# A change to a kernel

A Trainium2 kernel in Tile for eight cores. Each change is traced through the code before it is run; then its result is given, and at the end why.

## The inputs

From the reference program:

~~~python
kernel_name = 'mk_adj_ffn_d2_adj_256_33987d'
~~~

The reference program's inputs, by name, type and shape, before any split over the cores:

~~~text
x: bfloat16 [64, 256, 256]
adj: bfloat16 [64, 256, 256]
L0_gnn_theta: bfloat16 [256, 256]
L0_gnn_W_h: bfloat16 [256, 256]
L0_gnn_W_t: bfloat16 [256, 256]
L0_gnn_b_t: bfloat16 [256]
L0_ffn_W_ih: bfloat16 [1024, 256]
L0_ffn_W_hh: bfloat16 [1024, 256]
L0_ffn_b_ih: bfloat16 [1024]
L0_ffn_b_hh: bfloat16 [1024]
L0_ffn_W_lin: bfloat16 [2, 256]
L0_ffn_b_lin: bfloat16 [2]
L0_ffn_fw_att: bfloat16 [1, 256]
L0_ffn_bw_att: bfloat16 [1, 256]
L1_gnn_W: bfloat16 [256, 256]
L1_gnn_b: bfloat16 [256]
L1_ffn_Wt: bfloat16 [1024, 256]
L1_ffn_bt: bfloat16 [1024]
L1_ffn_sl_cvx: bfloat16 [1024, 8]
L1_ffn_of_cvx: bfloat16 [1024, 8]
L1_ffn_sl_ccv: bfloat16 [1024, 8]
L1_ffn_of_ccv: bfloat16 [1024, 8]
L1_ffn_alpha: bfloat16 [1024]
L1_ffn_Wc: bfloat16 [256, 1024]
L1_ffn_bc: bfloat16 [1024]
L1_ffn_Wg: bfloat16 [256, 1024]
L1_ffn_bg: bfloat16 [1024]
L1_ffn_Wd: bfloat16 [1024, 256]
L1_ffn_bd: bfloat16 [256]
~~~

## The kernel

This version passes the check below. Parts that the changes do not touch are left out, as marked.

~~~python
import concourse.bass as bass
import concourse.tile as tile
from concourse import mybir
from concourse.masks import make_identity
BF = mybir.dt.bfloat16
F32 = mybir.dt.float32
AF = mybir.ActivationFunctionType
OP = mybir.AluOpType
AX = mybir.AxisListType
PSUM = bass.MemoryType.PSUM
DRAM = bass.MemoryType.DRAM
NB = 8
N = 256
T = NB * N
NT = T // 512
HC = 1024
BIG = 1.0e30
def input_shard_spec():
    ax = ("core_a", "core_b", "hbm")
    return {"x": (ax, None, None), "adj": (ax, None, None)}
def kernel(tc, ins, outs):
    nc = tc.nc
    out = outs[0]
    V, S, PE, G, SY = nc.vector, nc.scalar, nc.tensor, nc.gpsimd, nc.sync
    with tc.tile_pool(name="keep", bufs=1) as keep, tc.tile_pool(
        name="dram", bufs=1, space=DRAM
    ) as dram:
        ident = keep.tile([128, 128], BF, name="ident")
        make_identity(nc, ident[:])
        ones = keep.tile([128, 128], BF, name="ones")
        V.memset(ones[:], 1.0)
        n256 = keep.tile([128, 128], BF, name="n256")
        V.memset(n256[:], -1.0 / 256.0)
        c256 = keep.tile([128, 1], BF, name="c256")
        V.memset(c256[:], 1.0 / 256.0)
        mhalf = keep.tile([128, 16], F32, name="mhalf")
        V.memset(mhalf[:], -0.5)
        nident = keep.tile([128, 128], BF, name="nident")
        V.tensor_scalar(nident[:], ident[:], -1.0, None, OP.mult)
        cdiag = keep.tile([128, 128], BF, name="cdiag")
        V.tensor_tensor(cdiag[:], ident[:], n256[:], OP.add)
        dsel = keep.tile([128, 129], BF, name="dsel")
        V.memset(dsel[:], 0.0)
        V.tensor_copy(dsel[:, 0:128], ident[:])
        V.tensor_tensor(dsel[:, 1:129], dsel[:, 1:129], ident[:], OP.subtract)
        dselq = keep.tile([128, 33], BF, name="dselq")
        for j in range(4):
            V.tensor_copy(dselq[32 * j:32 * j + 32, :], dsel[32 * j:32 * j + 32, 32 * j:32 * j + 33])
        for j in range(1, 4):
            V.tensor_copy(dselq[32 * j:32 * j + 32, 0:1], ident[32 * j:32 * j + 32, 32 * j:32 * j + 1])
        xnT = keep.tile([128, 2, T], BF, name="xnT")
        cst = keep.tile([128, 8], F32, name="cst")
        ap_ = keep.tile([128, 8, 16], F32, name="ap_")
        lo_ = keep.tile([128, 8, 16], F32, name="lo_")
        hi_ = keep.tile([128, 8, 16], F32, name="hi_")
        wd = keep.tile([128, 8, 128], F32, name="wd")
        w2f = keep.tile([128, 8, 128], F32, name="w2f")
        wb = keep.tile([128, 3, 256], F32, name="wb")
        w0 = keep.tile([128, 8], F32, name="w0")
        def colload(pool, name, nm, k, eng=None):
            raw = pool.tile([128, k], BF, name=nm + "_r")
            with nc.allow_non_contiguous_dma(reason="small vector"):
                (eng or G).dma_start(raw[:], ins[name].rearrange("(k p) -> p k", p=128))
            t = pool.tile([128, k], F32, name=nm)
            V.tensor_copy(t[:], raw[:])
            return t
        def rsqrt(dst, src):
            G.tensor_tensor(dst, src, mhalf[:, 0:src.shape[-1]], OP.pow)
        with tc.tile_pool(name="res", bufs=1) as res:
            xT = res.tile([128, 2, T], F32, name="xT")
            adjT = res.tile([128, NB, 2, N], BF, name="adjT")
            disB = res.tile([128, T], BF, name="disB")
            discol = res.tile([128, 16], F32, name="discol")
            W1c = res.tile([128, 2, 256], BF, name="W1c")
            b1tb = res.tile([128, 2, NB], F32, name="b1tb")
            tb = res.tile([128, 2, NB], F32, name="tb")
            with tc.tile_pool(name="lw", bufs=1) as lw, tc.tile_pool(name="pw", bufs=3) as aw:
                wihT = lw.tile([128, 2, 1024], BF, name="wihT")
                whhT = lw.tile([128, 2, 1024], BF, name="whhT")
                brow = lw.tile([2, 1024], BF, name="brow")
                xnat = lw.tile([128, 16, 256], BF, name="xnat")
                anat = lw.tile([128, 16, 256], BF, name="anat")
                Fa = lw.tile([128, 16, 256], BF, name="Fa")
                xr = ins["x"].rearrange("b (h p) d -> p (b h) d", p=128)
                ar = ins["adj"].rearrange("b (h p) d -> p (b h) d", p=128)
                for i in range(4):
                    SY.dma_start(xnat[:, 4 * i:4 * i + 4, :], xr[:, 4 * i:4 * i + 4, :])
                for i in range(4):
                    S.dma_start(anat[:, 4 * i:4 * i + 4, :], ar[:, 4 * i:4 * i + 4, :])
                Wcat = lw.tile([128, 2, 3, 256], BF, name="Wcat")
                for q, nm in enumerate(("theta", "W_h", "W_t")):
                    SY.dma_start(Wcat[:, :, q, :], ins["L0_gnn_" + nm].rearrange("(k p) e -> p k e", p=128))
                btr = lw.tile([1, 256], BF, name="btr")
                SY.dma_start(btr[:], ins["L0_gnn_b_t"][:].unsqueeze(0))
                raws = []
                for nm in ("W_ih", "W_hh"):
                    raw = lw.tile([128, 8, 256], BF, name="raw" + nm)
                    SY.dma_start(raw[:], ins["L0_ffn_" + nm].rearrange("(g p) d -> p g d", p=128))
                    raws.append(raw)
                SY.dma_start(brow[0:1, :], ins["L0_ffn_b_ih"][:].unsqueeze(0))
                SY.dma_start(brow[1:2, :], ins["L0_ffn_b_hh"][:].unsqueeze(0))
                W1 = lw.tile([128, 2, 256], BF, name="W1")
                SY.dma_start(W1[:], ins["L1_gnn_W"].rearrange("(k p) e -> p k e", p=128))
                ncol = lw.tile([128, 16], F32, name="ncol")
                mv = lw.tile([128, 2, 16, 2], F32, name="mv")
                rs = lw.tile([128, 2, 16], F32, name="rs")
                def transpose2(dst, src, tps, eng):
                    tp = tps.tile([128, 2, 256], BF, name="tp")
                    for h in range(2):
                        for k in range(2):
                            PE.transpose(tp[:, k, h * 128:(h + 1) * 128], src(h, k), ident[:])
                    if eng is S:
                        S.activation(dst, tp[:], AF.Copy)
                    else:
                        eng.tensor_copy(dst, tp[:])
                def ln_nat(src, tiles, xout):
                    n = len(tiles)
                    st = aw.tile([128, n, 6], F32, name="st")
                    vt = aw.tile([128, n], F32, name="vt")
                    rt = aw.tile([128, n], F32, name="rt")
                    mt = aw.tile([128, n, 2], F32, name="mt")
                    for a, i in enumerate(tiles):
                        yield "V", 0.34
                        V.bn_stats(st[:, a, :], src[:, i, :])
                    for a, i in enumerate(tiles):
                        yield "V", 0.08
                        V.bn_aggr(mt[:, a, :], st[:, a, :])
                    yield "V", 0.07
                    V.tensor_scalar(vt[:], mt[:, :, 1], 1e-5, None, OP.add)
                    yield "G", 1.0
                    rsqrt(rt[:], vt[:])
                    xn = aw.tile([128, n, 256], BF, name="xn")
                    for a, i in enumerate(tiles):
                        yield "V", 0.26
                        V.tensor_scalar(xn[:, a, :], src[:, i, :], mt[:, a, 0:1], rt[:, a:a + 1], OP.subtract, OP.mult)
                    xout.append(xn)
                def gnn0(h, wk, batch):
                    todo = []
                    def fin(pb, u, ex):
                        yield "V", 0.2
                        V.tensor_scalar(ex, ex, -1.0, None, OP.add)
                        yield "V", 0.34
                        V.tensor_tensor(u, u, ex, OP.max)
                        xv_ = xnat[:].rearrange("p (b h) d -> p h b d", h=2)[:, h, 2 * pb:2 * pb + 2, :]
                        yield "V", 0.34
                        V.tensor_tensor(xv_, xv_, u.rearrange("p (b d) -> p b d", b=2), OP.add)
                    if batch:
                        ua = lw.tile([128, 4, 512], BF, name="ua")
                        ea = lw.tile([128, 4, 512], BF, name="ea")
                    for pb in range(4):
                        pt = {}
                        for nm, q in (("het", 1), ("gt", 2)):
                            ps = wk.tile([128, 2, 256], F32, name="wk")
                            first = True
                            for bb in range(2):
                                i = 2 * (2 * pb + bb) + h
                                for k in range(2):
                                    yield "P", 0.11
                                    PE.matmul(ps[:, bb, :], xnT[:, k, i * 128:(i + 1) * 128], Wcat[:, k, q, :], start=first, stop=(q == 1 and k == 1), skip_group_check=True)
                                    first = False
                                if q == 2:
                                    yield "P", 0.11
                                    PE.matmul(ps[:, bb, :], ones[0:1, :], btr[:], start=False, stop=True, skip_group_check=True)
                            dst = aw.tile([128, 512], BF, name=nm)
                            yield "A", 0.57
                            S.activation(dst[:], ps[:].rearrange("p b d -> p (b d)"), AF.Copy if q == 1 else AF.Tanh, scale=1.0 if q == 1 else 0.5)
                            pt[nm] = dst
                        het, gate = pt["het"], pt["gt"]
                        ps = wk.tile([128, 2, 256], F32, name="wk")
                        first = True
                        for bb in range(2):
                            b = 2 * pb + bb
                            for j in range(2):
                                yield "P", 0.11
                                PE.matmul(ps[:, bb, :], adjT[:, b, j, h * 128:(h + 1) * 128], Fa[:, 2 * b + j, :], start=first, stop=(j == 1), skip_group_check=True)
                                first = False
                        if batch:
                            u, ex = ua[:, pb, :], ea[:, pb, :]
                        else:
                            u = aw.tile([128, 512], BF, name="u")[:]
                            ex = aw.tile([128, 512], BF, name="ex")[:]
                        yield "V", 0.2
                        V.tensor_scalar(gate[:], gate[:], 0.5, 0.5, OP.mult, OP.add)
                        for bb in range(2):
                            i = 2 * (2 * pb + bb) + h
                            yield "V", 0.33
                            V.scalar_tensor_tensor(u[:, bb * 256:(bb + 1) * 256], ps[:, bb, :], ncol[:, i:i + 1], het[:, bb * 256:(bb + 1) * 256], OP.mult, OP.subtract)
                        yield "V", 0.34
                        V.tensor_tensor(u, u, gate[:], OP.mult)
# ... lines 190 to 192 left out
                        V.tensor_scalar(ex, u, 0.0, None, OP.min)
                        if batch:
                            todo.append((pb, u, ex))
                        else:
                            yield "A", 0.57
                            S.activation(ex, ex, AF.Exp)
                            yield from fin(pb, u, ex)
                            yield from ln1(h, pb, wk)
                    if batch:
                        yield "A", 1.9
                        S.activation(ea[:], ea[:], AF.Exp)
                        for a in todo:
                            yield from fin(*a)
                            yield from ln1(h, a[0], wk)
                def ln1(h, pb, wk):
                    xo = []
                    yield from ln_nat(xnat, [2 * (2 * pb + bb) + h for bb in range(2)], xo)
                    tp = wk.tile([128, 2, 256], BF, name="wk")
                    for bb in range(2):
                        for k in range(2):
                            yield "P", 0.1
                            PE.transpose(tp[:, k, bb * 128:(bb + 1) * 128], xo[0][:, bb, k * 128:(k + 1) * 128], ident[:])
                    dst = x1nT[:].rearrange("p k (b h t) -> p k h b t", h=2, b=NB)[:, :, h, 2 * pb:2 * pb + 2, :]
                    if h:
                        for k in range(2):
                            yield "V", 0.34
                            V.tensor_copy(dst[:, k], tp[:, k].rearrange("p (b t) -> p b t", b=2))
                    else:
                        yield "A", 0.57
                        S.activation(dst, tp[:].rearrange("p k (b t) -> p k b t", b=2), AF.Copy)
                def run(gen):
                    for _ in gen:
                        pass
                x1nT = lw.tile([128, 2, T], BF, name="x1nT")
                with tc.tile_pool(name="aps", bufs=2, space=PSUM) as tps, tc.tile_pool(name="awk", bufs=6, space=PSUM) as wk:
                    acol = lw.tile([128, 16], F32, name="acol")
                    for q in range(4):
                        xo = []
                        run(ln_nat(xnat, list(range(4 * q, 4 * q + 4)), xo))
                        xn = xo[0]
                        for i in range(2):
                            a = 4 * q + 2 * i
                            transpose2(xnT[:, :, a * 128:(a + 2) * 128], lambda h, k: xn[:, 2 * i + h, k * 128:(k + 1) * 128], tps, S)
                    for b in range(NB):
                        for h in range(2):
                            junk = aw.tile([128, 256], BF, name="junk")
                            S.activation(junk[:], anat[:, 2 * b + h, :], AF.Abs, accum_out=acol[:, 2 * b + h:2 * b + h + 1])
                        tp = tps.tile([128, 2, 256], BF, name="tp")
                        for h in range(2):
                            for j in range(2):
                                PE.transpose(tp[:, j, h * 128:(h + 1) * 128], anat[:, 2 * b + h, j * 128:(j + 1) * 128], ident[:])
                        V.tensor_copy(adjT[:, b], tp[:])
                        if b % 4 == 3:
                            sl = slice(2 * b - 6, 2 * b + 2)
                            V.tensor_scalar(acol[:, sl], acol[:, sl], 1e-6, None, OP.add)
                            rsqrt(ncol[:, sl], acol[:, sl])
                    for raw, dst in zip(raws, (wihT, whhT)):
                        for g2 in range(4):
                            transpose2(dst[:, :, g2 * 256:(g2 + 1) * 256], lambda h, k: raw[:, 2 * g2 + h, k * 128:(k + 1) * 128], tps, V if g2 % 2 else S)
                    for i in range(16):
                        ps = wk.tile([128, 256], F32, name="wk")
                        for k in range(2):
                            PE.matmul(ps[:], xnT[:, k, i * 128:(i + 1) * 128], Wcat[:, k, 0, :], start=(k == 0), stop=(k == 1))
                        S.activation(Fa[:, i, :], ps[:], AF.Copy, scale=ncol[:, i:i + 1])
                    run(gnn0(0, wk, False))
                hs = lw.tile([128, N, 2, NB], BF, name="hs")
                with tc.tile_pool(name="lps", bufs=2, space=PSUM) as lps, tc.tile_pool(
                    name="lwk", bufs=1, space=PSUM
                ) as wk, tc.tile_pool(name="lcp", bufs=1, space=PSUM) as lcp, tc.tile_pool(
                    name="lt", bufs=3
                ) as lt, tc.tile_pool(name="c", bufs=1) as pc, tc.tile_pool(name="cw", bufs=2) as cw:
                    xv = x1nT[:].rearrange("p k (b t) -> p k t b", b=NB)
                    SG = 16
                    cc2 = lcp.tile([128, 2, 16, 2], F32, name="cc2")
                    V.memset(cc2[:], 0.0)
                    d0 = [pc.tile([128, 16, 2], F32, name=f"d0_{i}") for i in range(2)]
                    d1 = [pc.tile([128, 16, 2], F32, name=f"d1_{i}") for i in range(2)]
                    for i in range(2):
                        V.memset(d0[i][:], 0.0)
                    def row2(nm):
                        r = pc.tile([128, 2], BF, name=nm + "r")
                        with nc.allow_non_contiguous_dma(reason="small vector"):
                            SY.dma_start(r[:], ins["L0_ffn_" + nm].rearrange("o (k p) -> p (o k)", p=128))
                        return r
                    fwr, bwr = row2("fw_att"), row2("bw_att")
                    wl = pc.tile([128, 2, 2], BF, name="wl")
                    with nc.allow_non_contiguous_dma(reason="small matrix"):
                        for k in range(2):
                            SY.dma_start(wl[:, k, :], ins["L0_ffn_W_lin"][:, k * 128:(k + 1) * 128].rearrange("l p -> p l"))
                    bl = pc.tile([128, 2], BF, name="bl")
                    SY.dma_start(bl[:], ins["L0_ffn_b_lin"][:].unsqueeze(0).broadcast_to([128, 2]))
                    b1r = pc.tile([128, 2], BF, name="b1r")
                    with nc.allow_non_contiguous_dma(reason="small vector"):
                        SY.dma_start(b1r[:], ins["L1_gnn_b"].rearrange("(k p) -> p k", p=128))
                    wtb = pc.tile([128, 8, 256], BF, name="wtb")
                    SY.dma_start(wtb[:], ins["L1_ffn_Wt"].rearrange("(g p) d -> p g d", p=128))
                    cols = {}
                    for nm in ("alpha", "bt"):
                        cols[nm] = pc.tile([128, 8], BF, name=nm + "_r")
                        with nc.allow_non_contiguous_dma(reason="small vector"):
                            SY.dma_start(cols[nm][:], ins["L1_ffn_" + nm].rearrange("(k p) -> p k", p=128))
                    slof = {}
                    for nm in ("cvx", "ccv"):
                        for pre in ("sl_", "of_"):
                            slof[pre + nm] = pc.tile([128, 8, 8], BF, name="r" + pre + nm)
                            SY.dma_start(slof[pre + nm][:], ins["L1_ffn_" + pre + nm].rearrange("(g p) e -> p g e", p=128))
                    def residual():
                        for b in range(NB):
                            tp = wk.tile([128, 2, 256], BF, name="wk")
                            for h in range(2):
                                for k in range(2):
                                    yield "P", 0.1
                                    PE.transpose(tp[:, k, h * 128:(h + 1) * 128], xnat[:, 2 * b + h, k * 128:(k + 1) * 128], ident[:])
                            for k in range(2):
                                yield "V", 0.34
                                V.tensor_copy(xT[:, k, b * 256:(b + 1) * 256], tp[:, k])
                    def gnn1_consts():
                        cp = wk.tile([128, 16], F32, name="wk")
# ... lines 311 to 317 left out
                        dgc = pc.tile([128, 16], F32, name="dgc")
                        zc = pc.tile([128, 16], F32, name="zc")
# ... lines 320 to 330 left out
                        for j in range(NT):
                            ps = wk.tile([128, 512], F32, name="wk")
                            dgm = cw.tile([128, 4, 128], BF, name="dgm")
# ... lines 334 to 342 left out
                        ps = wk.tile([128, 2, 256], F32, name="wk")
# ... lines 344 to 352 left out
                    fw = pc.tile([128, 2], F32, name="fw")
                    bw = pc.tile([128, 2], F32, name="bw")
                    fb = pc.tile([128, 2], F32, name="fb")
                    nfw = pc.tile([128, 2], F32, name="nfw")
                    bd1 = pc.tile([128, 1], F32, name="bd1")
                    b1 = pc.tile([128, 2], F32, name="b1")
                    CTS = (64, 64, 64, 32, 16, 16)
                    scm = {}
                    for CT in sorted(set(CTS)):
                        scm[CT] = pc.tile([128, NB, CT], BF, name=f"scm{CT}")
# ... lines 363 to 378 left out
                    def mix(t1, CT):
# ... lines 380 to 383 left out
                        ps = wk.tile([128, n], F32, name="wk")
# ... lines 385 to 390 left out
                        mask = cw.tile([128, CT, NB], BF, name="mask")
                        yield "V", 0.07 + n * 0.001
                        V.tensor_scalar(mask[:].rearrange("p t b -> p (t b)"), ps[:], bd1[:, 0:1], 0.0, OP.add, OP.is_gt)
                        for k in range(2):
                            w = cw.tile([128, NB, CT], F32, name=f"w{k}")
# ... lines 396 to 400 left out
                            m2 = cw.tile([128, CT, NB], BF, name=f"m2{k}")
                            yield "V", 0.2
                            V.tensor_scalar(m2[:], mask[:], nfw[:, k:k + 1], 2.0, OP.mult, OP.add)
                            m3 = cw.tile([128, NB, CT], F32, name=f"m3{k}")
                            yield en, n * 0.002
                            E.tensor_tensor(m3[:].rearrange("p b t -> p t b"), m2[:], hs[:, tsl, k, :], OP.mult)
                            inc = cw.tile([128, NB, CT], F32, name=f"inc{k}")
# ... lines 408 to 415 left out
                    def hull():
# ... lines 417 to 426 left out
                        bt = pc.tile([128, 8], F32, name="bt")
                        yield "V", 0.1
                        V.tensor_copy(bt[:], cols["bt"][:])
                        sp = pc.tile([128, 2, 8], F32, name="sp")
# ... lines 431 to 433 left out
                        jlt = pc.tile([128, 8, 8], F32, name="jlt")
# ... lines 435 to 438 left out
                        k0 = pc.tile([128, 2, 8], F32, name="k0")
                        for q, nm in ((0, "cvx"), (1, "ccv")):
                            ab = []
                            for pre in ("sl_", "of_"):
                                d_ = pc.tile([128, 8, 8], F32, name="s" + pre + nm)
# ... lines 444 to 447 left out
                            tmp = pc.tile([128, 8, 8], F32, name="tmpl")
# ... lines 449 to 453 left out
                            dead = pc.tile([128, 8, 8], F32, name="dead")
                            M = 4
                            for g in range(0, 8, M):
                                gs = slice(g, g + M)
                                def t64(nm_):
                                    return pc.tile([128, M, 8, 8], F32, name=nm_)
# ... lines 460 to 506 left out
                            rb = pc.tile([128, 8, 8], BF, name="rb")
# ... lines 508 to 511 left out
                            live = pc.tile([128, 8, 8], F32, name="live")
# ... lines 513 to 519 left out
                        c0 = pc.tile([128, 8, 16], F32, name="c0")
# ... lines 521 to 530 left out
                        def __init__(self, gens):
                            self.gens = list(gens)
                            self.cur = None
                            self.pend = None
                        def peek(self, t):
                            while self.pend is None:
                                if self.cur is None:
                                    k = next((i for i, (r, _) in enumerate(self.gens) if r <= t), None)
                                    if k is None:
                                        return None
                                    self.cur = self.gens.pop(k)[1]
                                self.pend = next(self.cur, None)
                                if self.pend is None:
                                    self.cur = None
                            return self.pend
# ... lines 546 to 563 left out
                        def drain(self, t):
                            while self.unit(t, 1e9) is not None:
                                pass
                    def xproj(t0, banks):
                        banks["fo"] = lps.tile([128, 2, SG, 16], F32, name="pfo")
                        banks["g"] = lps.tile([128, SG, 16], F32, name="pg")
                        banks["i"] = lps.tile([128, SG, 16], F32, name="pi")
# ... lines 571 to 581 left out
                    def flat(ap):
                        return ap.rearrange("p a b -> p (a b)")
# ... lines 584 to 592 left out
                    ET = mybir.EngineType
                    with tc.manual_schedule(engines={ET.PE, ET.Activation, ET.DVE}):
# ... lines 595 to 598 left out
                        for t in range(N):
# ... lines 600 to 611 left out
                            def rec(ps, gts):
                                if t == 0:
                                    return
                                for gi, g in enumerate(gts):
                                    gs = slice(g * 128, (g + 1) * 128)
                                    for k in range(2):
                                        PE.matmul(ps[:, gi * 8:(gi + 1) * 8], whhT[:, k, gs], hs[:, t - 1, k, :], start=False, stop=(k == 1), skip_group_check=True)
                            rec(pfo[:, 0, s_], (2, 3))
                            sf = lt.tile([128, 16], F32, name="sf")
# ... lines 621 to 626 left out
                            so = lt.tile([128, 16], F32, name="so")
# ... lines 628 to 630 left out
                            th = lt.tile([128, 16], F32, name="lth")
                            S.activation(th[:], cur[:, :, 1], AF.Tanh)
                            V.tensor_tensor(hs[:, t].rearrange("p k b -> p (k b)"), so[:], th[:], OP.mult)
                            if nxg is not None:
                                for _ in range(2):
                                    next(nxg, None)
                            if t + 1 < N:
                                e = early.unit(t, 0.5)
                                if e is None:
                                    e = main.unit(t, 0.5)
                                if e != "V":
# ... lines 642 to 645 left out
                    for k in range(2):
                        V.tensor_scalar(tb[:, k, :], carry[k], bw[:, k:k + 1], None, OP.mult)
                        V.tensor_scalar(b1tb[:, k, :], tb[:, k, :], b1[:, k:k + 1], None, OP.add)
            x3 = keep.tile([128, 2, T], BF, name="x3")
            xdr = dram.tile([128, 2, T], BF, name="xdr")
            XQ = keep.tile([128, 8, 512], BF, name="XQ")
            with tc.tile_pool(name="ew", bufs=2) as ew, tc.tile_pool(name="eps", bufs=1, space=PSUM) as eps:
                def center_sq(src, var):
                    ce = eps.tile([128, 2, 512], F32, name="ce", bufs=2)
                    for k in range(2):
                        for q in range(2):
                            PE.matmul(ce[:, k, :], (cdiag if q == k else n256)[:], src[:, q, :], start=(q == 0), stop=(q == 1))
                    sq = ew.tile([128, 2, 512], BF, name="sq")
                    S.activation(sq[:], ce[:], AF.Square)
                    vp = eps.tile([128, 4], F32, name="vp")
                    for i in range(4):
                        for k in range(2):
                            PE.matmul(vp[:, i:i + 1], sq[:, k, i * 128:(i + 1) * 128], c256[:], start=(i == 0 and k == 0), stop=(k == 1), skip_group_check=True)
                    V.tensor_scalar(var, vp[:], 1e-5, None, OP.add)
                    return ce
                for j in range(NT):
                    js = slice(j * 512, (j + 1) * 512)
                    xb = ew.tile([128, 2, 512], BF, name="xb")
                    for k in range(2):
                        for bb in range(2):
                            b = 2 * j + bb
                            V.tensor_scalar(xb[:, k, bb * 256:(bb + 1) * 256], xT[:, k, b * 256:(b + 1) * 256], tb[:, k, b:b + 1], None, OP.add)
                    vt = ew.tile([128, 4], F32, name="vt")
                    center_sq(xb[:], vt[:])
                    sc = ew.tile([128, 4], F32, name="sc")
                    rsqrt(sc[:], vt[:])
                    G.tensor_tensor(sc[:], sc[:], discol[:, 4 * j:4 * j + 4], OP.mult)
                    F = ew.tile([128, 4, 256], BF, name="F")
                    for i in range(4):
                        if i % 2 == 0:
                            ps = eps.tile([128, 2, 256], F32, name="Fp")
                        for k in range(2):
                            PE.matmul(ps[:, i % 2, :], xb[:, k, i * 128:(i + 1) * 128], W1c[:, k, :], start=(i % 2 == 0 and k == 0), stop=(k == 1), skip_group_check=True)
                        S.activation(F[:, i, :], ps[:, i % 2, :], AF.Copy, scale=sc[:, i:i + 1])
                    for e in range(2):
                        es = slice(e * 128, (e + 1) * 128)
                        ps = eps.tile([128, 512], F32, name="ag")
                        first = True
                        for bb in range(2):
                            for m in range(2):
                                PE.matmul(ps[:, bb * 256:(bb + 1) * 256], F[:, 2 * bb + m, es], adjT[:, 2 * j + bb, m, :], start=first, stop=False, skip_group_check=True)
                                first = False
                            for m in range(2):
                                PE.matmul(ps[:, bb * 256 + m * 128:bb * 256 + (m + 1) * 128], F[:, 2 * bb + m, es], ident[:], start=False, stop=(m == 1), skip_group_check=True)
                        u = ew.tile([128, 512], F32, name="u")
                        V.tensor_tensor(u[:], ps[:], disB[:, js], OP.mult)
                        for bb in range(2):
                            b = 2 * j + bb
                            V.scalar_tensor_tensor(x3[:, e, b * 256:(b + 1) * 256], u[:, bb * 256:(bb + 1) * 256], b1tb[:, e, b:b + 1], xT[:, e, b * 256:(b + 1) * 256], OP.add, OP.add)
                    vt = ew.tile([128, 4], F32, name="vt")
                    ce = center_sq(x3[:, :, js], vt[:])
                    rc = ew.tile([128, 4], F32, name="rc")
                    rsqrt(rc[:], vt[:])
                    ps = eps.tile([128, 512], F32, name="rp")
                    for i in range(4):
                        dgm = ew.tile([128, 128], BF, name="dgm")
                        V.tensor_scalar(dgm[:], ident[:], rc[:, i:i + 1], None, OP.mult)
                        PE.matmul(ps[:, i * 128:(i + 1) * 128], ones[:], dgm[:], start=(i == 0), stop=True, skip_group_check=True)
                    rsb = ew.tile([128, 512], BF, name="rsb")
                    S.activation(rsb[:], ps[:], AF.Copy)
                    V.tensor_tensor(xnT[:, :, js], ce[:], rsb[:].unsqueeze(1).broadcast_to([128, 2, 512]), OP.mult)
                    dlt = ew.tile([128, 512], BF, name="dlt")
                    V.tensor_tensor(dlt[:], xnT[:, 1, js], xnT[:, 0, js], OP.subtract)
                    SY.dma_start(xdr[:, 0, js], dlt[:])
                    SY.dma_start(xdr[:, 1, js], xnT[:, 0, js])
                    for k in range(2):
                        for q in range(4):
                            (SY if k else G).dma_start(XQ[32 * j:32 * j + 32, 4 * k + q, :], xnT[32 * q:32 * q + 32, k, js])
        with tc.tile_pool(name="f", bufs=1) as pf:
            TT = pf.tile([128, 8, T], BF, name="TT")
            TF = TT[:].rearrange("p g t -> p (g t)")
            with tc.tile_pool(name="xb", bufs=3) as pxb, tc.tile_pool(
                name="y", bufs=3
            ) as py, tc.tile_pool(name="r", bufs=3) as pr:
                OFS = 2 * T + HC
                dve_tiles = [(2, HC)] + [(g, 0) for g in range(3, 8)]
                def dve_pair(p):
                    xd = pxb.tile([128, 2, T], BF, name="xd")
                    SY.dma_start(xd[:], xdr[p:p + 1, :, :].broadcast_to([128, 2, T]))
                    if p == 0:
                        yb, ya, yc = TF[:, OFS:4 * T], TF[:, 4 * T:6 * T], TF[:, 6 * T:8 * T]
                    else:
                        yb = py.tile([128, 2 * T - HC], BF, name="yb")[:]
                        ya = py.tile([128, 2 * T], BF, name="ya")[:]
                        yc = py.tile([128, 2 * T], BF, name="yc")[:]
                    xX = xd[:, 1, :]
                    for dst, c0_, tiles in ((yc, 0, ((6, 0, T), (7, 0, T))), (ya, 0, ((4, 0, T), (5, 0, T))), (yb, 0, ((2, HC, T), (3, 0, T)))):
                        o = 0
                        for g, a0, a1 in tiles:
                            V.tensor_scalar(dst[:, o:o + a1 - a0], xd[:, 0, a0:a1], wd[:, g, p:p + 1], w2f[:, g, p:p + 1], OP.max, OP.add)
                            o += a1 - a0
                    G.dma_start(ya.rearrange("p (a t) -> p a t", a=2), xdr[p:p + 1, 1, :].unsqueeze(1).broadcast_to([128, 2, T]), accum_op=OP.add)
                    G.dma_start(yb[:, 0:T - HC], xdr[p:p + 1, 1, HC:T].broadcast_to([128, T - HC]), accum_op=OP.add)
                    G.dma_start(yb[:, T - HC:], xdr[p:p + 1, 1, :].broadcast_to([128, T]), accum_op=OP.add)
                    ycv = yc.rearrange("p (a t) -> p a t", a=2)
                    G.tensor_tensor(ycv, ycv, xX.unsqueeze(1).broadcast_to([128, 2, T]), OP.add)
                    return yb, ya, yc
                def dve_max(ys):
                    yb, ya, yc = ys
                    for y, c0_, c1_ in ((ya, 4 * T, 6 * T), (yb, OFS, 4 * T), (yc, 6 * T, 8 * T)):
                        V.tensor_tensor(TF[:, c0_:c1_], TF[:, c0_:c1_], y, OP.max)
                def dve_stream():
                    lag = []
                    for p in range(128):
                        ys = dve_pair(p)
                        if p:
                            lag.append(ys)
                        if len(lag) > 2:
                            dve_max(lag.pop(0))
                        yield
                    for ys in lag:
                        dve_max(ys)
                def act_stream(tps):
                    regs = [tps.tile([128, T], F32, name=f"reg{g}") for g in range(2)]
                    def xq1(g, blk, c, first):
                        for j in range(4):
                            js = slice(32 * j, 32 * j + 32)
                            PE.matmul(regs[g][:, j * 512:(j + 1) * 512], dselq[js, c:c + 1].broadcast_to([32, 128]), XQ[js, blk, :], start=first, stop=False, skip_group_check=True, tile_position=(32 * j, 0))
                    def upd(g, d):
                        if d % 32 == 0:
                            xq1(g, d // 32 - 1, 32, False)
                            if d < 256:
                                xq1(g, d // 32, 0, False)
                        else:
                            xq1(g, d // 32, d % 32, d == 1)
                    for g in range(2):
                        upd(g, 1)
                    for d in range(1, 256):
                        for g in range(2):
                            r = pr.tile([128, T], BF, name="rr")
# ... lines 781 to 788 left out
                def act_stream2(tps):
                    regs = [tps.tile([128, 512], F32, name=f"rh{q}") for q in range(HC // 512)]
                    def upd(q, d):
                        qs = slice(q * 512, (q + 1) * 512)
                        if d % 128 == 0:
                            PE.matmul(regs[q][:], dsel[:, 128:129].broadcast_to([128, 128]), xnT[:, d // 128 - 1, qs], start=False, stop=False, skip_group_check=True)
                            if d < 256:
                                PE.matmul(regs[q][:], dsel[:, 0:1].broadcast_to([128, 128]), xnT[:, d // 128, qs], start=False, stop=False, skip_group_check=True)
                        else:
                            PE.matmul(regs[q][:], dsel[:, d % 128:d % 128 + 1].broadcast_to([128, 128]), xnT[:, d // 128, qs], start=(d == 1), stop=False, skip_group_check=True)
                    for q in range(HC // 512):
                        upd(q, 1)
                    for d in range(1, 256):
                        for q in range(HC // 512):
                            r = pr.tile([128, 512], BF, name="rr2")
# ... lines 804 to 811 left out
                def step(gen):
                    return next(gen, "end") != "end"
                with tc.tile_pool(name="tps", bufs=1, space=PSUM) as tps:
# ... lines 815 to 821 left out
                with tc.tile_pool(name="tps2", bufs=1, space=PSUM) as tps2:
# ... lines 823 to 827 left out
            with tc.tile_pool(name="g", bufs=1) as pg, tc.tile_pool(
                name="gw", bufs=2
            ) as gw, tc.tile_pool(name="gps", bufs=2, space=PSUM) as gps:
                Wc = pg.tile([128, 2, 1024], BF, name="Wc")
                SY.dma_start(Wc[:], ins["L1_ffn_Wc"].rearrange("(k p) e -> p k e", p=128))
                Wg = pg.tile([128, 2, 1024], BF, name="Wg")
                SY.dma_start(Wg[:], ins["L1_ffn_Wg"].rearrange("(k p) e -> p k e", p=128))
                Wd = pg.tile([128, 8, 256], BF, name="Wd")
# ... lines 836 to 839 left out
                bd = pg.tile([1, 256], BF, name="bd")
                SY.dma_start(bd[:], ins["L1_ffn_bd"][:].unsqueeze(0))
                dg = pg.tile([128, 8, 16, 128], BF, name="dg")
                H = 1024
                for h in range(2):
                    hsl = slice(h * H, (h + 1) * H)
                    fus = pg.tile([128, 8, H], BF, name="fus", bufs=2)
                    for g in range(8):
                        cl = gw.tile([128, H], BF, name="cl")
                        gt = gw.tile([128, H], BF, name="gt")
                        for W, bb, dst, fn, sc in ((Wc, bc, cl, AF.Gelu, 1.0), (Wg, bg, gt, AF.Tanh, 0.5)):
                            for q in range(2):
                                ps = gps.tile([128, 512], F32, name="fps")
# ... lines 853 to 856 left out
                        acc = gps.tile([128, H], F32, name="acc")
                        for e in range(16):
                            if h == 0:
                                S.activation(dg[:, g, e, :], ident[:], AF.Copy, scale=ap_[:, g, e:e + 1])
                            cz = gw.tile([128, H], BF, name="cz", bufs=4)
# ... lines 862 to 864 left out
                        tr = gw.tile([128, H], BF, name="tr")
# ... lines 866 to 869 left out
                    for hh in range(2):
                        ob = pg.tile([128, 4, 256], BF, name="ob", bufs=2)
                        for i in range(4):
                            o = hh * 512 + i * 128
                            ps = gps.tile([128, 256], F32, name="ops", bufs=2)
# ... lines 875 to 880 left out
                        every = dram.tile([128, 8, 1024], BF, name="every", bufs=4)
# ... lines 882 to 891 left out
~~~

## The check

Each version is built for the chip and then run in the instruction-level simulator with its race detector on. The run must end, and the outputs must be finite and agree with the reference within bounds. A version can fail by a data race, a semaphore race, a deadlock, NaN or inf, wrong values, a read of memory that it has not written, or a refusal by the build. The simulator fills memory that was never written with NaN and refuses most reads of bytes that still belong to an earlier tile. Tile gives a tile its slot at its first write; tiles of one tag take their slots in the order in which the code first writes them, while other ready work may be reordered; a deadlock over slots is found when the kernel is built. The race detector takes semaphore waits and drains, with what follows from them, as order. Queue order serves between TensorE's matmuls and transposes, except in the row-tile case below; on another engine it does not order a compute instruction's write after an earlier compute instruction's read, whatever the distance. It also counts as data races, when nothing orders them, two engines on one PSUM bank and 32-partition quadrant, reads included; two matmuls from different row tiles of one tiling mode into one bank and quadrant; and two Pool instructions in which different Q7 cores both read or both write the same 16 partitions, the cores being counted from each operand's start partition. A wait on an engine's compute instruction covers its earlier compute instructions. Most reads of SBUF or PSUM bytes last written under another tensor's name are refused, padding included.

## Change 1, to the kernel above

~~~diff
--- before.py
+++ after.py
@@ -74,12 +74,14 @@
             W1c = res.tile([128, 2, 256], BF, name="W1c")
             b1tb = res.tile([128, 2, NB], F32, name="b1tb")
             tb = res.tile([128, 2, NB], F32, name="tb")
-            with tc.tile_pool(name="lw", bufs=1) as lw, tc.tile_pool(name="pw", bufs=3) as aw:
+            with tc.tile_pool(name="lw", bufs=1) as lw, tc.tile_pool(name="pw", bufs=4) as aw:
                 wihT = lw.tile([128, 2, 1024], BF, name="wihT")
                 whhT = lw.tile([128, 2, 1024], BF, name="whhT")
                 brow = lw.tile([2, 1024], BF, name="brow")
                 xnat = lw.tile([128, 16, 256], BF, name="xnat")
-                anat = lw.tile([128, 16, 256], BF, name="anat")
+                rwc = tc.tile_pool(name="rw", bufs=1)
+                rw = rwc.__enter__()
+                anat = rw.tile([128, 16, 256], BF, name="anat")
                 Fa = lw.tile([128, 16, 256], BF, name="Fa")
                 xr = ins["x"].rearrange("b (h p) d -> p (b h) d", p=128)
                 ar = ins["adj"].rearrange("b (h p) d -> p (b h) d", p=128)
@@ -94,7 +96,7 @@
                 SY.dma_start(btr[:], ins["L0_gnn_b_t"][:].unsqueeze(0))
                 raws = []
                 for nm in ("W_ih", "W_hh"):
-                    raw = lw.tile([128, 8, 256], BF, name="raw" + nm)
+                    raw = rw.tile([128, 8, 256], BF, name="raw" + nm)
                     SY.dma_start(raw[:], ins["L0_ffn_" + nm].rearrange("(g p) d -> p g d", p=128))
                     raws.append(raw)
                 SY.dma_start(brow[0:1, :], ins["L0_ffn_b_ih"][:].unsqueeze(0))
@@ -147,7 +149,7 @@
                     if batch:
                         ua = lw.tile([128, 4, 512], BF, name="ua")
                         ea = lw.tile([128, 4, 512], BF, name="ea")
-                    for pb in range(4):
+                    def part(pb):
                         pt = {}
                         for nm, q in (("het", 1), ("gt", 2)):
                             ps = wk.tile([128, 2, 256], F32, name="wk")
@@ -198,6 +200,15 @@
                             S.activation(ex, ex, AF.Exp)
                             yield from fin(pb, u, ex)
                             yield from ln1(h, pb, wk)
+                    if not batch:
+                        parts = [part(pb) for pb in range(4)]
+                        while parts:
+                            for g_ in list(parts):
+                                if next(g_, None) is None:
+                                    parts.remove(g_)
+                        return
+                    for pb in range(4):
+                        yield from part(pb)
                     if batch:
                         yield "A", 1.9
                         S.activation(ea[:], ea[:], AF.Exp)
@@ -255,6 +266,7 @@
                             PE.matmul(ps[:], xnT[:, k, i * 128:(i + 1) * 128], Wcat[:, k, 0, :], start=(k == 0), stop=(k == 1))
                         S.activation(Fa[:, i, :], ps[:], AF.Copy, scale=ncol[:, i:i + 1])
                     run(gnn0(0, wk, False))
+                rwc.__exit__(None, None, None)
                 hs = lw.tile([128, N, 2, NB], BF, name="hs")
                 with tc.tile_pool(name="lps", bufs=2, space=PSUM) as lps, tc.tile_pool(
                     name="lwk", bufs=1, space=PSUM
@@ -649,42 +661,47 @@
             x3 = keep.tile([128, 2, T], BF, name="x3")
             xdr = dram.tile([128, 2, T], BF, name="xdr")
             XQ = keep.tile([128, 8, 512], BF, name="XQ")
-            with tc.tile_pool(name="ew", bufs=2) as ew, tc.tile_pool(name="eps", bufs=1, space=PSUM) as eps:
-                def center_sq(src, var):
-                    ce = eps.tile([128, 2, 512], F32, name="ce", bufs=2)
+            with tc.tile_pool(name="ew", bufs=3) as ew, tc.tile_pool(name="eps", bufs=1, space=PSUM) as eps:
+                def center_sq(src, var, tag):
+                    ce = eps.tile([128, 2, 512], F32, name=tag)
                     for k in range(2):
                         for q in range(2):
                             PE.matmul(ce[:, k, :], (cdiag if q == k else n256)[:], src[:, q, :], start=(q == 0), stop=(q == 1))
                     sq = ew.tile([128, 2, 512], BF, name="sq")
                     S.activation(sq[:], ce[:], AF.Square)
-                    vp = eps.tile([128, 4], F32, name="vp")
+                    vp = eps.tile([128, 4], F32, name="sm", bufs=2)
                     for i in range(4):
                         for k in range(2):
                             PE.matmul(vp[:, i:i + 1], sq[:, k, i * 128:(i + 1) * 128], c256[:], start=(i == 0 and k == 0), stop=(k == 1), skip_group_check=True)
                     V.tensor_scalar(var, vp[:], 1e-5, None, OP.add)
                     return ce
-                for j in range(NT):
-                    js = slice(j * 512, (j + 1) * 512)
-                    xb = ew.tile([128, 2, 512], BF, name="xb")
-                    for k in range(2):
-                        for bb in range(2):
+                st_ = [{} for _ in range(NT)]
+                def stage_a(j):
+                    d = st_[j]
+                    xb = d["xb"] = ew.tile([128, 2, 512], BF, name="xb")
+                    for bb in range(2):
+                        for k in range(2):
                             b = 2 * j + bb
-                            V.tensor_scalar(xb[:, k, bb * 256:(bb + 1) * 256], xT[:, k, b * 256:(b + 1) * 256], tb[:, k, b:b + 1], None, OP.add)
+                            S.activation(xb[:, k, bb * 256:(bb + 1) * 256], xT[:, k, b * 256:(b + 1) * 256], AF.Identity, bias=tb[:, k, b:b + 1], scale=1.0)
                     vt = ew.tile([128, 4], F32, name="vt")
-                    center_sq(xb[:], vt[:])
-                    sc = ew.tile([128, 4], F32, name="sc")
+                    center_sq(xb[:], vt[:], "ca")
+                    sc = d["sc"] = ew.tile([128, 4], F32, name="sc")
                     rsqrt(sc[:], vt[:])
                     G.tensor_tensor(sc[:], sc[:], discol[:, 4 * j:4 * j + 4], OP.mult)
+                def stage_b(j):
+                    d = st_[j]
+                    js = slice(j * 512, (j + 1) * 512)
+                    xb, sc = d["xb"], d["sc"]
                     F = ew.tile([128, 4, 256], BF, name="F")
                     for i in range(4):
                         if i % 2 == 0:
-                            ps = eps.tile([128, 2, 256], F32, name="Fp")
+                            ps = eps.tile([128, 2, 256], F32, name="wk", bufs=2)
                         for k in range(2):
                             PE.matmul(ps[:, i % 2, :], xb[:, k, i * 128:(i + 1) * 128], W1c[:, k, :], start=(i % 2 == 0 and k == 0), stop=(k == 1), skip_group_check=True)
                         S.activation(F[:, i, :], ps[:, i % 2, :], AF.Copy, scale=sc[:, i:i + 1])
                     for e in range(2):
                         es = slice(e * 128, (e + 1) * 128)
-                        ps = eps.tile([128, 512], F32, name="ag")
+                        ps = eps.tile([128, 512], F32, name="wk", bufs=2)
                         first = True
                         for bb in range(2):
                             for m in range(2):
@@ -697,18 +714,24 @@
                         for bb in range(2):
                             b = 2 * j + bb
                             V.scalar_tensor_tensor(x3[:, e, b * 256:(b + 1) * 256], u[:, bb * 256:(bb + 1) * 256], b1tb[:, e, b:b + 1], xT[:, e, b * 256:(b + 1) * 256], OP.add, OP.add)
+                def stage_c(j):
+                    d = st_[j]
+                    js = slice(j * 512, (j + 1) * 512)
                     vt = ew.tile([128, 4], F32, name="vt")
-                    ce = center_sq(x3[:, :, js], vt[:])
-                    rc = ew.tile([128, 4], F32, name="rc")
+                    d["ce"] = center_sq(x3[:, :, js], vt[:], "cc")
+                    rc = d["rc"] = ew.tile([128, 4], F32, name="rc")
                     rsqrt(rc[:], vt[:])
-                    ps = eps.tile([128, 512], F32, name="rp")
+                def stage_d(j):
+                    d = st_[j]
+                    js = slice(j * 512, (j + 1) * 512)
+                    ps = eps.tile([128, 512], F32, name="sm", bufs=2)
                     for i in range(4):
-                        dgm = ew.tile([128, 128], BF, name="dgm")
-                        V.tensor_scalar(dgm[:], ident[:], rc[:, i:i + 1], None, OP.mult)
+                        dgm = ew.tile([128, 128], BF, name="dgm", bufs=4)
+                        V.tensor_scalar(dgm[:], ident[:], d["rc"][:, i:i + 1], None, OP.mult)
                         PE.matmul(ps[:, i * 128:(i + 1) * 128], ones[:], dgm[:], start=(i == 0), stop=True, skip_group_check=True)
                     rsb = ew.tile([128, 512], BF, name="rsb")
                     S.activation(rsb[:], ps[:], AF.Copy)
-                    V.tensor_tensor(xnT[:, :, js], ce[:], rsb[:].unsqueeze(1).broadcast_to([128, 2, 512]), OP.mult)
+                    V.tensor_tensor(xnT[:, :, js], d["ce"][:], rsb[:].unsqueeze(1).broadcast_to([128, 2, 512]), OP.mult)
                     dlt = ew.tile([128, 512], BF, name="dlt")
                     V.tensor_tensor(dlt[:], xnT[:, 1, js], xnT[:, 0, js], OP.subtract)
                     SY.dma_start(xdr[:, 0, js], dlt[:])
@@ -716,6 +739,10 @@
                     for k in range(2):
                         for q in range(4):
                             (SY if k else G).dma_start(XQ[32 * j:32 * j + 32, 4 * k + q, :], xnT[32 * q:32 * q + 32, k, js])
+                for i in range(NT + 3):
+                    for k, f in ((3, stage_d), (2, stage_c), (1, stage_b), (0, stage_a)):
+                        if 0 <= i - k < NT:
+                            f(i - k)
         with tc.tile_pool(name="f", bufs=1) as pf:
             TT = pf.tile([128, 8, T], BF, name="TT")
             TF = TT[:].rearrange("p g t -> p (g t)")
~~~

### Trace

1. The diff, hunk by hunk.
 - Pool `pw` goes from `bufs=3` to `bufs=4`. A new SBUF pool `rw` is opened by hand, and `anat` moves into it from `lw`.
 - `rawW_ih` and `rawW_hh` move to `rw`.
 - The loop body of `gnn0` becomes `part(pb)`. With `batch` false, four parts are stepped in turn. With `batch` true, they run one after another.
 - `rwc.__exit__` is placed before `hs`.
 - `ew` goes to `bufs=3`. The eps tags become `ca`, `cc`, `sm` (2) and `wk` (2).
 - The `j` loop becomes `stage_a` to `stage_d`. `xb` is now made on ScalarE with `AF.Identity`, and `dgm` gets 4 buffers.
 - A driver loop of `NT + 3` trips calls the stages in the order d, c, b, a.

2. Lifetime of `rw`. Does any printed line read `anat` or a `raw` tile after the exit? `anat` is read by `AF.Abs` and by `PE.transpose(tp[:, j, ...], anat...)`. The raws are read in `transpose2(dst[...], lambda h, k: raw[...])`. All of these are coded before `run(gnn0(0, wk, False))`, which precedes the exit. Later printed code reads `adjT`, `whhT` and `xnat`, which live in `res` and `lw`. The lambdas over `raw` are called at once, so no late binding survives. `gnn1_consts` is partly left out and no printed line of it names `anat`.

3. Order of the pools. `rw` enters after `lw` and `aw`. `aps` and `awk` enter later and leave earlier, so the exit of `rw` is last-in, first-out. `x1nT` is taken from `lw` while `rw` is open; taking a tile from an older pool while a newer one is open is already how `keep` supplies `x3`. Pools opened later (`lt`, `c`, `cw`) may receive the bytes of `anat`. Their DMA or memset then has to wait for the last transposes of `anat`; those lie earlier in the code and need nothing from the later pools. The wait comes from the tile releases that Tile generates, and it runs forward only.

4. Space. `anat` is 16*256*2 = 8192 bytes and each raw is 8*256*2 = 4096, so `rw` holds 16384 in all. The large tags of `aw` are `xn` 2048, `het`, `gt`, `u`, `ex` 1024 each and `junk` 512. That is 6656 plus a few hundred, so one more buffer costs about 7 KiB. In the recurrent phase 16 KiB leaves and 7 KiB arrives. In the first phase `keep` is about 38 KiB, `res` 30, `lw` about 56, `aw` 27 and `rw` 16, near 167 of about 208 KiB usable. It fits.

5. Interleaved parts as Python. Does `return` cut the function short? `gnn0` is a generator because `yield from part(pb)` remains in it. On the first `next` with `batch` false it runs the whole while loop and ends, and `run` then stops. The yields are tuples, so `next(g_, None) is None` means exhaustion only. `pb`, `pt`, `u`, `ex`, `ps`, `het` and `gate` are locals of each `part`, so parts do not overwrite each other's names. Iteration is over `list(parts)`, so removal is safe. The left-out three lines sit in the same body.

6. PSUM under interleaving. Tag `wk` has 6 slots; `aps` takes 2 banks, 8 in all. On the first round parts 0 to 3 write `het` banks, taking 4 slots. After four matmul yields each, part 0 issues its activation, then allocates `gt`, then the others follow. Every part finishes reading one PSUM tile before the code first writes its next: `het` by activation, `gt` by activation, the aggregate by `scalar_tensor_tensor`, and `tp` at the end. At most 4 are live against 6. The ninth tile waits only for reads coded earlier. No cycle.

7. Do the interleaved accumulations harm each other? The Trainium skill's PSUM page says a `first_mm` clears bits in its whole bank for the written quadrants. Each part holds its own 2 KiB tile, [2,256] fp32, one bank. The `start=first` of part 1 therefore cannot clear bits of part 0. Within a part the order is unchanged: the first matmul starts the bank, the second half overwrites on clear bits.

8. SBUF slots under interleaving. Each part holds one `het`, `gt`, `u`, `ex`, `st`, `vt`, `rt`, `mt` and `xn`. Four parts against 4 buffers gives no slot request that must wait for a later instruction. With the old 3, part 3 would have asked for `het` before part 0 had finished, so the count matters and it matches. The parts touch separate `xnat` tiles, `2 * (2 * pb + bb) + h`, and separate `x1nT` slices, so outputs do not overlap.

9. PSUM of `eps`. `ca` and `cc` are [2,512] fp32 = 4096 bytes, 2 banks each. `sm` is 2 × 1 and `wk` is 2 × 1. Total 2+2+2+2 = 8 banks, exactly full. Tags follow the `name`: the recurrent phase fits 8 banks only that way, 3×2 for `pfo`, `pg`, `pi`, plus 1 and 1.

10. The driver. NT = 4, i = 0..6. Trip 0: a(0). Trip 1: b(0), a(1). Trip 3: d(0), c(1), b(2), a(3). Trip 6: d(3). Each stage runs for j = 0..3. Is `cc` with one buffer a deadlock? `ce(j)` is written in c(j) and last read in d(j) by `V.tensor_tensor(xnT[:, :, js], d["ce"][:], ...)`. On the next trip d(j) is coded before c(j+1), so the slot is free before its next first write. The order of the tuple `((3, stage_d), (2, stage_c), ...)` closes this.

11. Other carried tiles. `xb` and `sc` go from a(j) to b(j), and b(j) precedes a(j+1); 3 buffers suffice. `rc` goes from c(j) to d(j), with d first. `sm` tiles are used up inside `center_sq` or `stage_d`. `wk` in `stage_b` takes four tiles in turn, each read before the next request. `x3[:, :, js]` is fully written in b(j) before c(j) reads it. `js` is defined in b, c and d, and a does not use it.

12. The new ScalarE operand. `AF.Identity` with `bias=tb[:, k, b:b + 1]` is an fp32 [128,1] pointer and `scale=1.0`; the ScalarE page allows per-partition bias. Input `xT` is SBUF fp32, output bf16. It gives x + tb, the same value as the old VectorE add. `tb` is written at the end of the recurrent phase. Legal.

13. Space for `ew`: about 10 KiB per buffer, so near 31 KiB, opened after `lw` has closed. It fits easily.

14. Weighing. No step found an unordered access, a slot cycle or a changed value. The riskiest new access is the single-buffer `cc` carried across a trip, closed by running `stage_d` ahead of `stage_c`. Next is the early release of `anat`, closed by all its printed reads lying before the exit. The remaining doubt is in the left-out lines. The forecast is that the version passes.

Verdict before the run: it passes the check (chance of passing: 88 in 100).

### Result

The version passed the check.

## Why change 1 passed

A near version deadlocked:

~~~text
concourse.bass_interp.DeadlockException: Deadlock detected!
Tile cc_9129 (needed by I-9130, InstMatmult from kernel.py::669) is waiting for a slot of tag 'cc' (without tag= or offset=, a tile's tag is its name) of pool 'eps' (bufs=1); all of that tag's slots are held by cc_9042.
If the tiles on a line above must be live at the same time, raise bufs= for their tag or give some of them another tag.
Core 0, ins I-9131, InstMatmult from kernel.py::669 deadlocked waiting for instruction I-9130, InstMatmult from kernel.py::669 to start in instruction I-9131
[cut]
~~~

From that version to this one:

~~~diff
--- before.py
+++ after.py
@@ -741,5 +741,5 @@
                             (SY if k else G).dma_start(XQ[32 * j:32 * j + 32, 4 * k + q, :], xnT[32 * q:32 * q + 32, k, js])
                 for i in range(NT + 3):
-                    for k, f in enumerate((stage_a, stage_b, stage_c, stage_d)):
+                    for k, f in ((3, stage_d), (2, stage_c), (1, stage_b), (0, stage_a)):
                         if 0 <= i - k < NT:
                             f(i - k)
~~~

The place most likely to break is tag `cc`, which has one slot: `ce = eps.tile([128, 2, 512], F32, name=tag)` in a pool with `bufs=1`. `stage_c(j)` first writes that tile. Its last reader is in `stage_d(j)`, coded in the next trip: `V.tensor_tensor(xnT[:, :, js], d["ce"][:], ...)`.

Tile hands out the slots of one tag in code order, so the order is safe when that read is coded before `stage_c(j+1)` first writes its own `cc`. The tuple `((3, stage_d), (2, stage_c), (1, stage_b), (0, stage_a))` does this: trip 3 runs d(0), then c(1).

The near version used `enumerate((stage_a, stage_b, stage_c, stage_d))`. Its trip 3 runs c(1) before d(0), so the matmul of c(1) asks for the slot that c(0) still holds. Other ready work may be reordered, but d(0) cannot run ahead: its read of `cc` needs `rsb`, which comes from its `sm` tile, and in code order that tile is first written after the `vp` tile of tag `sm` in c(1), which needs c(1)'s own `cc`. That link is read from the code; the message names only `cc`. The message says just that: `cc_9129` is "waiting for a slot of tag 'cc'" and "all of that tag's slots are held by cc_9042". That these two are the tiles of c(1) and c(0) is likely; the message does not give `j`. The deciding rule, slots in first-write order, is Tile's; the message shows the wait and does not state the rule.

The old loop used two `ce` slots, with each tile read within its own `j` trip. At 8 banks `eps` is full, so the order, not a second slot, protects `cc`.

The trace in hindsight. Step 10 decided it: it asked whether single-buffer `cc` deadlocks and closed the question with the tuple order, the very line in which the near version differs. Recounted, `eps` is 2+2+2+2 = 8 banks, `rw` is 16384 bytes, and the large `aw` tags sum to 6656 bytes. Step 5 noted that three lines of the `gnn0` body are left out; step 2 made a like reservation for `gnn1_consts`. The pass settles in the simulator the doubts over the early exit of `rw`, the four interleaved parts and the `AF.Identity` bias operand. A chip run of this version: not run.

To carry over. When a loop is split into stages that carry a single-slot tile from one trip to the next, check that the stage with the tile's last read is coded before the stage that first writes the tag's next tile.
